# Order of the vector engine's start-up work (row statistics and the first preparation turns) in a hand-synchronised graph-attention plus mixture-of-experts kernel

A Trainium2 kernel in raw Bass, reviewed for correctness before it was run.

## The reference

~~~python
import numpy as np
import jax
import jax.numpy as jnp
def _softmax(x, axis=-1):
    return jax.nn.softmax(x, axis=axis)
def _gelu(x):
    return jax.nn.gelu(x, approximate=True)
def _silu(x):
    return jax.nn.silu(x)
def _sigmoid(x):
    return jax.nn.sigmoid(x)
def _layernorm(x, axis=-1, eps=1e-05):
    m = jnp.mean(x, axis=axis, keepdims=True)
    v = jnp.var(x, axis=axis, keepdims=True)
    return (x - m) / jnp.sqrt(v + eps)
def _scatter_add(tgt, idx, src, axis=0):
    return tgt.at[idx].add(src)
def _segment_sum(src, seg, n):
    return jax.ops.segment_sum(src, seg, n)
kernel_name = 'mk_adj_ffn_d1_adj_r2_ece151'
def setup_inputs(seed: int=0):
    np.random.seed(seed)
    _w = jnp.asarray
    def _rec_inputs():
        import jax
        import jax.numpy as jnp
        _gk = jax.random.key(seed)
        x = -0.0005207 + 1.001 * jax.random.normal(jax.random.fold_in(_gk, 1), (4096, 128), jnp.float32)
        _a = jax.random.bernoulli(jax.random.fold_in(_gk, 2), 0.00195312, (4096, 4096))
        adj = _a.astype(jnp.int32)
        return (x, adj)
    x, adj = _rec_inputs()
    def _L0_gnn_setup():
        import jax, jax.numpy as jnp
        import numpy as np
        N, D, H = (4096, 128, 128)
        KEEP_RATIO = 0.5
        TEMP = 1.0
        COS_EPS = 0.0001
        NEG = -9000000000000000.0
        def _cos_normalize(x):
            n = jnp.linalg.norm(x, axis=-1, keepdims=True)
            return x / jnp.maximum(n, COS_EPS)
        key = jax.random.key(seed)
        k1, k2, k3, k4 = jax.random.split(key, 4)
        features = jax.random.normal(k1, (N, D), dtype=jnp.float32)
        adj = jax.random.randint(k2, (N, N), 0, 2, dtype=jnp.int32)
        Wq = jax.random.normal(k3, (H, D), dtype=jnp.float32) * 0.001
        Wk = jax.random.normal(k4, (H, D), dtype=jnp.float32) * 0.001
        return {'features': features, 'adj': adj, 'Wq': Wq, 'Wk': Wk}
    _L0_gnn_all = _L0_gnn_setup()
    _L0_gnn_in = {k: v for k, v in _L0_gnn_all.items() if k in ('Wq', 'Wk')}
    del _L0_gnn_all
    def _L0_ffn_setup():
        import jax, jax.numpy as jnp
        import numpy as np
        D_MODEL = 128
        EXPERT_DIM = 256
        NUM_EXPERTS = 8
        TOP_K = 2
        SEQ_LEN = 1024
        BATCH = 2
        key = jax.random.key(seed)
        ks = jax.random.split(key, 8)
        s = 0.02
        x = jax.random.normal(ks[0], (SEQ_LEN, BATCH, D_MODEL), dtype=jnp.float32)
        Wg = jax.random.normal(ks[1], (D_MODEL, NUM_EXPERTS), dtype=jnp.float32) * s
        bg = jax.random.normal(ks[2], (NUM_EXPERTS,), dtype=jnp.float32) * s
        bias = jnp.zeros((NUM_EXPERTS,), dtype=jnp.float32)
        W1 = jax.random.normal(ks[3], (NUM_EXPERTS, D_MODEL, EXPERT_DIM), dtype=jnp.float32) * s
        b1 = jax.random.normal(ks[4], (NUM_EXPERTS, EXPERT_DIM), dtype=jnp.float32) * s
        W2 = jax.random.normal(ks[5], (NUM_EXPERTS, EXPERT_DIM, D_MODEL), dtype=jnp.float32) * s
        b2 = jax.random.normal(ks[6], (NUM_EXPERTS, D_MODEL), dtype=jnp.float32) * s
        return {'x': x, 'Wg': Wg, 'bg': bg, 'bias': bias, 'W1': W1, 'b1': b1, 'W2': W2, 'b2': b2}
    _L0_ffn_all = _L0_ffn_setup()
    _L0_ffn_in = {k: v for k, v in _L0_ffn_all.items() if k in ('Wg', 'bg', 'bias', 'W1', 'b1', 'W2', 'b2')}
    del _L0_ffn_all
    return {'x': x, 'adj': adj, 'L0_gnn_Wq': _L0_gnn_in['Wq'], 'L0_gnn_Wk': _L0_gnn_in['Wk'], 'L0_ffn_Wg': _L0_ffn_in['Wg'], 'L0_ffn_bg': _L0_ffn_in['bg'], 'L0_ffn_bias': _L0_ffn_in['bias'], 'L0_ffn_W1': _L0_ffn_in['W1'], 'L0_ffn_b1': _L0_ffn_in['b1'], 'L0_ffn_W2': _L0_ffn_in['W2'], 'L0_ffn_b2': _L0_ffn_in['b2']}
def reference(x, adj, L0_gnn_Wq, L0_gnn_Wk, L0_ffn_Wg, L0_ffn_bg, L0_ffn_bias, L0_ffn_W1, L0_ffn_b1, L0_ffn_W2, L0_ffn_b2):
    import jax
    import jax.numpy as jnp
    def _L0_gnn_ref(features, adj, Wq, Wk):
        import jax, jax.numpy as jnp
        import numpy as np
        N, D, H = (4096, 128, 128)
        KEEP_RATIO = 0.5
        TEMP = 1.0
        COS_EPS = 0.0001
        NEG = -9000000000000000.0
        def _cos_normalize(x):
            n = jnp.linalg.norm(x, axis=-1, keepdims=True)
            return x / jnp.maximum(n, COS_EPS)
        Qn = _cos_normalize(features @ Wq.T)
        Kn = _cos_normalize(features @ Wk.T)
        raw_att = Kn @ Qn.T
        att = jnp.where(adj > 0, raw_att, NEG) * TEMP
        att = jax.nn.softmax(att, axis=1)
        prop_fea = att @ features
        adj_mask = (jnp.sum(adj, axis=1) > 0).astype(features.dtype)[:, None]
        prop_fea = adj_mask * prop_fea + (1.0 - adj_mask) * features
        return (1.0 - KEEP_RATIO) * prop_fea + KEEP_RATIO * features
    def _L0_ffn_ref(x, Wg, bg, bias, W1, b1, W2, b2):
        import jax, jax.numpy as jnp
        import numpy as np
        D_MODEL = 128
        EXPERT_DIM = 256
        NUM_EXPERTS = 8
        TOP_K = 2
        SEQ_LEN = 1024
        BATCH = 2
        x_flat = x.reshape(-1, D_MODEL)
        gate_logits = x_flat @ Wg + bg + bias
        topk_vals, topk_idx = jax.lax.top_k(gate_logits, TOP_K)
        topk_w = jax.nn.softmax(topk_vals, axis=-1)
        combine = (jax.nn.one_hot(topk_idx, NUM_EXPERTS, dtype=x.dtype) * topk_w[..., None]).sum(axis=1)
        h = jax.nn.relu(jnp.einsum('td,edh->teh', x_flat, W1) + b1)
        y = jnp.einsum('teh,ehd->ted', h, W2) + b2
        out = jnp.einsum('ted,te->td', y, combine)
        return out.reshape(x.shape)
    x = x + _L0_gnn_ref(_layernorm(x, axis=-1), adj, L0_gnn_Wq, L0_gnn_Wk)
    x = x + _L0_ffn_ref(_layernorm(x, axis=-1)[None], L0_ffn_Wg, L0_ffn_bg, L0_ffn_bias, L0_ffn_W1, L0_ffn_b1, L0_ffn_W2, L0_ffn_b2)[0]
    return x
_drawn_inputs = setup_inputs
def setup_inputs(seed=0):
    import zlib
    import numpy as np
    out = dict(_drawn_inputs(seed))
    spreads = {'L0_ffn_bias': (0.0, 0.418)}
    factors = {'L0_gnn_Wq': 25.468,
     'L0_gnn_Wk': 25.715,
     'L0_ffn_bg': 8.0,
     'L0_ffn_W1': 2.852,
     'L0_ffn_b1': 28.162,
     'L0_ffn_b2': 5.85}
    for name, (base, spread) in spreads.items():
        noise = np.random.default_rng([zlib.crc32(name.encode()), seed]).standard_normal(out[name].shape)
        drawn = base * np.exp(spread * noise) if base else spread * noise
        out[name] = jnp.asarray(drawn.astype(out[name].dtype))
    for name, factor in factors.items():
        out[name] = (out[name] * factor).astype(out[name].dtype)
    return out
~~~

## The kernel before

This version deadlocked:

~~~text
DeadlockException: Deadlock detected!
simulate(): machine quiescent with 32 timeline(s) still parked — deadlock:
  core 0 I-1261: parked on DeviceAcquire { device: Engine { engine: PE, component: WAIT_STAGE }, role: OTHER, parts: DeviceParts { mask: 65535, mode: 0 } }
  core 0 I-1261: parked on SemWait { wait: SyncWait { sync_type: semaphore, id: 119, ant_name: Some("xc_ok"), wait_mode: sem_ge_imm, wait_value: Some(3), wait_reg: None }, receive_overhead_ns: 29 }
  core 0 I-1262: parked on DeviceAcquire { device: Engine { engine: PE, component: WAIT_STAGE }, role: OTHER, parts: DeviceParts { mask: 65535, mode: 0 } }
  core 0 I-1263: parked on DeviceAcquire { device: Engine { engine: PE, component: WAIT_STAGE }, role: OTHER, parts: DeviceParts { mask: 65535, mode: 0 } }
  core 0 I-1264: parked on DeviceAcquire { device: Engine { engine: PE, component: WAIT_STAGE }, role: OTHER, parts: DeviceParts { mask: 65535, mode: 0 } }
  core 0 I-1266: parked on DeviceAcquire { device: Engine { engine: PE, component: WAIT_STAGE }, role: OTHER, parts: DeviceParts { mask: 65535, mode: 0 } }
  core 0 I-158: parked on SemWait { wait: SyncWait { sync_type: semaphore, id: 117, ant_name: Some("st_ok"), wait_mode: sem_ge_imm, wait_value: Some(4), wait_reg: None }, receive_overhead_ns: 35 }
  core 0 I-160: parked on DeviceAcquire { device: Engine { engine: Pool, component: WAIT_STAGE }, role: OTHER, parts: DeviceParts { mask: 65535, mode: 0 } }
[cut]
~~~

~~~python
from contextlib import ExitStack
import concourse.bass as bass
from concourse import mybir
F32 = mybir.dt.float32
F16 = mybir.dt.float16
BF16 = mybir.dt.bfloat16
I32 = mybir.dt.int32
ALU = mybir.AluOpType
ACT = mybir.ActivationFunctionType
AX_X = mybir.AxisListType.X
P = 128
SUB = 4
PAIR = 2
AHEAD = 4
RING = 8
LN_EPS = 1e-5
COS_EPS = 1e-4
W_SCALE = 64.0
UNIT_SCALE = 256.0
MASK = -float(2 ** 30)
TINY = 1e-30
LEAST = 1.2e-38
def gnn_moe_layer(nc, x, adj, Wq, Wk, Wg, bg, bias, W1, b1, W2, b2, out):
    N, D = x.shape
    E_N, _, F = W1.shape
    T = N // P
    CH = SUB * P
    C = N // CH
    SW = PAIR * P
    S = N // SW
    QS = 4
    QW = QS * SW
    NQ = N // QW
    FB = F // P
    B = E_N * FB
    LAG = 2
    MID, LATE = S // 2, 3 * S // 4
    PREP = 4
    PIECES = 8
    SC = 1.0 / (UNIT_SCALE * UNIT_SCALE)
    assert B == S and D == P and FB == PAIR
    with ExitStack() as ctx:
        def sb(name, shape, dt):
            return ctx.enter_context(nc.sbuf_tensor(name, shape, dt))
        def ps(name, shape, dt):
            return ctx.enter_context(nc.psum_tensor(name, shape, dt))
        def sem(name):
            return ctx.enter_context(nc.semaphore(name))
        base = sb("base", [P, T, D], F32)
        xn = sb("xn", [P, T, D], F32)
        xa = sb("xa", [P, T, D + 1], F16)
        xl = sb("xl", [P, T, D], BF16)
        kqh = sb("kqh", [P, 2, N], F16)
        kql = sb("kql", [P, 2, N], BF16)
        adj_in = sb("adj_in", [P, 2, SUB, QW], I32)
        noedge = sb("noedge", [P, RING, SUB, SW], BF16)
        e_f = sb("e_f", [P, 2, PAIR * CH], F32)
        e_h = sb("e_h", [P, 2, PAIR * CH], F16)
        e_l = sb("e_l", [P, 2, PAIR * CH], BF16)
        w1h = sb("w1h", [P, E_N * F], F16)
        w1l = sb("w1l", [P, E_N * F], BF16)
        w2h = sb("w2h", [P, B * D], F16)
        w2l = sb("w2l", [P, B * D], BF16)
        w1_in = sb("w1_in", [P, E_N * F], F32)
        w2_in = sb("w2_in", [P, B * D], F32)
        wkq_in = sb("wkq_in", [P, 2, D], F32)
        wkqh = sb("wkqh", [P, 2 * D], F16)
        wkql = sb("wkql", [P, 2 * D], BF16)
        wg = sb("wg", [P, E_N], F32)
        wgh = sb("wgh", [P, E_N], F16)
        wgl = sb("wgl", [P, E_N], BF16)
        gb = sb("gb", [P, 2, E_N], F32)
        b1_in = sb("b1_in", [B, P], F32)
        b1c = sb("b1c", [P, B], F32)
        b2_in = sb("b2_in", [E_N, 3, D], F32)
        b2_s = sb("b2_s", [E_N, 3, D], BF16)
        b2_p = sb("b2_p", [3, E_N, D], BF16)
        ones3 = sb("ones3", [3, P], BF16)
        zero1 = sb("zero1", [1, 2 * D], F16)
        ident = sb("ident", [P, P], F32)
        ident_h = sb("ident_h", [P, P], F16)
        ident_b = sb("ident_b", [P, P], BF16)
        mask_i = sb("mask_i", [P, P], BF16)
        half = sb("half", [P, T], F32)
        least = sb("least", [P, E_N, E_N], F32)
        st = sb("st", [P, T, 6], F32)
        mv = sb("mv", [P, T, 2], F32)
        veps = sb("veps", [P, T], F32)
        rstd = sb("rstd", [P, T], F32)
        xc = sb("xc", [P, 2, SUB, D], F32)
        xth = sb("xth", [P, 2, CH], F16)
        xtl = sb("xtl", [P, 2, CH], BF16)
        ss = sb("ss", [P, 2, SUB * 2], F32)
        rn = sb("rn", [P, 2, SUB * 2], F32)
        den = sb("den", [P, 2, SUB], F32)
        self_w = sb("self_w", [P, SUB], F32)
        lg = sb("lg", [P, SUB, E_N], F32)
        diff = sb("diff", [P, SUB, E_N, E_N], F32)
        rank = sb("rank", [P, SUB, E_N], F32)
        top = sb("top", [P, 2, SUB], F32)
        pe_ = sb("gate_e", [P, SUB, E_N], F32)
        cw = sb("cw", [P, 2, SUB, E_N], F32)
        kn, kch, kcl = e_f, e_h, e_l
        sq = noedge[:, AHEAD:].rearrange("p (u r) s j -> p u (r s j)", u=2).bitcast(F32)
        h_f = w1_in[:, 0:2 * CH].rearrange("p (u n) -> p u n", u=2)
        h_h = w1_in[:, 2 * CH:3 * CH].bitcast(F16).rearrange("p (u n) -> p u n", u=2)
        h_l = w1_in[:, 3 * CH:4 * CH].bitcast(BF16).rearrange("p (u n) -> p u n", u=2)
        x2h, x2l = kqh[:, 0, :], kql[:, 0, :]
        ps_s = ps("ps_s", [P, 2, PAIR * CH], F32)
        ps_o = ps("ps_o", [P, SUB, 2 * P], F32)
        ps_z = ps("ps_z", [P, CH], F32)
        ps_y = ps("ps_y", [P, SUB, D], F32)
        kq_rows = [ps_s[:, 0, :], ps_o[:].rearrange("p s d -> p (s d)")]
        y_of = [ps_y[:], ps_o[:, 0:2, :].rearrange("p s (h d) -> p (s h) d", d=D)]
        x_in = [sem(f"x_in{i}") for i in range(4)]
        w_in = sem("w_in")
        wff_in = sem("wff_in")
        adj_s = [sem("adj_in0"), sem("adj_in1")]
        b2_moved = sem("b2_moved")
        out_s = sem("out_s")
        k_set = sem("k_set")
        k_ok = sem("k_ok")
        wt_ps = sem("wt_ps")
        w_h = sem("w_h")
        w_l = sem("w_l")
        wff_h = sem("wff_h")
        b2_ok = sem("b2_ok")
        st_ok = sem("st_ok")
        rs_ok = sem("rs_ok")
        xc_ok = sem("xc_ok")
        xa_ok = sem("xa_ok")
        xn_ok = sem("xn_ok")
        xl_ok = sem("xl_ok")
        xt_ps = sem("xt_ps")
        xth_ok = sem("xth_ok")
        xtl_ok = sem("xtl_ok")
        kq_ps = sem("kq_ps")
        sq_ok = sem("sq_ok")
        ss_ok = sem("ss_ok")
        rn_ok = sem("rn_ok")
        kn_ok = sem("kn_ok")
        kch_ok = sem("kch_ok")
        kcl_ok = sem("kcl_ok")
        kt_ps = sem("kt_ps")
        kth_ok = sem("kth_ok")
        ktl_ok = sem("ktl_ok")
        conv = sem("conv")
        s_ps = sem("s_ps")
        e_ok = sem("e_ok")
        eh_ok = sem("eh_ok")
        el_ok = sem("el_ok")
        pv = sem("pv")
        o_free = sem("o_free")
        l2_st = sem("l2_st")
        l2_rs = sem("l2_rs")
        l2_x = sem("l2_x")
        t_ps = sem("t_ps")
        t_h = sem("t_h")
        t_l = sem("t_l")
        g_ps = sem("g_ps")
        g_rd = sem("g_rd")
        g_d = sem("g_d")
        g_e = sem("g_e")
        z_ps = sem("z_ps")
        h_ok = sem("h_ok")
        hh_ok = sem("hh_ok")
        hl_ok = sem("hl_ok")
        y_ps = sem("y_ps")
        done = sem("done")
        block = ctx.enter_context(nc.Block())
        def tile(m, t):
            return m[:, bass.ds(t, 1), :].rearrange("p a d -> p (a d)")
        def piece(i, parts):
            k, n = divmod(i, PIECES // 2)
            w = E_N * F // (PIECES // 2)
            return parts[k], (w1_in, w2_in)[k], slice(n * w, (n + 1) * w)
        def exists(n):
            return not isinstance(n, int) or 0 <= n < C
        def turns(eng, lo, turn):
            for n in range(lo, 1):
                turn(n, n % 2)
            with eng.Fori(1, C - 4, 2) as n1:
                for k in range(2):
                    turn(n1 + k, 1 - k)
            for n in range(C - 3, C + 1):
                turn(n, n % 2)
        def chunk_loops(eng, chunk):
            chunk(0, False, False)
            chunk(1, False, False)
            with eng.Fori(LAG, C - 1) as c:
                chunk(c, True, False)
            chunk(C - 1, True, True)
        @block.sync
        def _(sp):
            for i in range(4):
                n = T // 4
                sp.dma_start(base[:, i * n:(i + 1) * n, :],
                             x.rearrange("(i t p) d -> i p t d", i=4, p=P)[i]).then_inc(x_in[i], 16)
            rows = adj.rearrange("(c s p) (q w) -> c q p s w", s=SUB, p=P, w=QW)
            def load_adj(c, q):
                sp.dma_start(adj_in[:, q % 2], rows[c, q]).then_inc(adj_s[q % 2], 16)
            sp.wait_ge(wff_in, 32)
            for q in range(NQ):
                if q >= 2:
                    sp.wait_ge(conv, QS * (q - 1))
                load_adj(0, q)
            with sp.Fori(1, C) as c:
                for q in range(NQ):
                    sp.wait_ge(conv, c * S + QS * (q - 1))
                    load_adj(c, q)
            with sp.Fori(0, C) as c:
                sp.wait_ge(done, c + 1)
                sp.dma_start(out.rearrange("(c s p) d -> c p s d", s=SUB, p=P)[c],
                             base[:, bass.ds(c * SUB, SUB), :]).then_inc(out_s, 16)
            sp.wait_ge(out_s, 16 * C)
        @block.gpsimd
        def _(pool):
            for m, v in ((ident, 0.0), (ident_h, 0.0), (ident_b, 0.0), (mask_i, 0.0), (half, -0.5),
                         (least, LEAST), (ones3, 1.0), (zero1, 0.0)):
                nc.gpsimd.memset(m[:], v).then_inc(k_set, 1)
            nc.gpsimd.memset(xa[:, :, D:D + 1], 2.0).then_inc(k_set, 1)
            pool.wait_ge(k_set, 9)
            for m, v in ((ident, 1.0), (ident_h, 1.0), (ident_b, 1.0), (mask_i, MASK)):
                nc.gpsimd.affine_select(out=m[:], in_=m[:], compare_op=ALU.not_equal, fill=v, base=0,
                                        pattern=[[-1, P]], channel_multiplier=1).then_inc(k_ok, 1)
            nc.gpsimd.affine_select(out=least[:], in_=least[:], compare_op=ALU.is_ge, fill=0.0, base=0,
                                    pattern=[[-1, E_N], [1, E_N]], channel_multiplier=0).then_inc(k_ok, 1)
            for i in range(4):
                pool.wait_ge(st_ok, i + 1)
                r = slice(i * T // 4, (i + 1) * T // 4)
                nc.gpsimd.tensor_tensor(rstd[:, r], veps[:, r], half[:, r], ALU.pow).then_inc(rs_ok, 1)
            def turn(n, u):
                if exists(n + 2):
                    pool.wait_ge(xa_ok, n + 3)
                    t = bass.ds((n + 2) * SUB, SUB)
                    nc.gpsimd.tensor_tensor(xl[:, t, :], xc[:, u], xa[:, t, 0:D], ALU.subtract).then_inc(xl_ok, 1)
                if exists(n + 1):
                    pool.wait_ge(ss_ok, n + 2)
                    nc.gpsimd.tensor_tensor(rn[:, 1 - u], ss[:, 1 - u], half[:, 0:2 * SUB], ALU.pow).then_inc(rn_ok, 1)
                if exists(n):
                    pool.wait_ge(kch_ok, n + 1)
                    nc.gpsimd.tensor_tensor(kcl[:, u], kn[:, u], kch[:, u], ALU.subtract).then_inc(kcl_ok, 1)
            turns(pool, -3, turn)
            with pool.Fori(0, C) as c:
                pool.wait_ge(l2_st, c + 1)
                nc.gpsimd.tensor_tensor(rstd[:, 0:SUB], veps[:, 0:SUB], half[:, 0:SUB], ALU.pow).then_inc(l2_rs, 1)
        @block.scalar
        def _(act):
            A = nc.scalar
            for dst, src in ((wkq_in[:, 0, :], Wk), (wkq_in[:, 1, :], Wq),
                             (b1_in[:], b1.rearrange("e (b f) -> (e b) f", f=P)), (wg[:], Wg),
                             (b2_in[:, 0, :], b2),
                             (gb[:, 0, :], bg.rearrange("(a e) -> a e", a=1).broadcast_to([P, E_N])),
                             (gb[:, 1, :], bias.rearrange("(a e) -> a e", a=1).broadcast_to([P, E_N]))):
                act.dma_start(dst, src).then_inc(w_in, 16)
            act.dma_start(w1_in[:].rearrange("p (e f) -> p e f", e=E_N),
                          W1.rearrange("e d f -> d e f")).then_inc(wff_in, 16)
            act.dma_start(w2_in[:].rearrange("p (g d) -> p g d", d=D),
                          W2.rearrange("e (b f) d -> f (e b) d", f=P)).then_inc(wff_in, 16)
            act.wait_ge(wt_ps, 1)
            A.activation(wkqh[:], ps_y[:, 0:2, :].rearrange("p a d -> p (a d)"), ACT.Copy, scale=W_SCALE).then_inc(w_h, 1)
            A.activation(b1c[:], ps_y[:, 2, 0:B], ACT.Copy)
            A.activation(wgh[:], wg[:], ACT.Copy, scale=W_SCALE).then_inc(w_h, 1)
            def turn(n, u):
                if exists(n):
                    act.wait_ge(kn_ok, n + 1)
                    if exists(n - 2):
                        act.wait_ge(kt_ps, n - 1)
                    A.activation(kch[:, u], kn[:, u], ACT.Copy).then_inc(kch_ok, 1)
                if exists(n - 1):
                    act.wait_ge(kt_ps, n)
                    A.activation(kqh[:, :, bass.ds((n - 1) * CH, CH)],
                                 ps_s[:, 1, 0:CH].bitcast(F16).rearrange("p (k i) -> p k i", k=2),
                                 ACT.Copy).then_inc(kth_ok, 1)
                if exists(n + 2):
                    act.wait_ge(kq_ps, n + 3)
                    A.activation(sq[:, u], kq_rows[u], ACT.Square).then_inc(sq_ok, 1)
                if exists(n + 3):
                    t = bass.ds((n + 3) * SUB, SUB)
                    act.wait_ge(xc_ok, n + 4)
                    A.activation(xa[:, t, 0:D], xc[:, 1 - u], ACT.Copy).then_inc(xa_ok, 1)
                    act.wait_ge(xt_ps, n + 4)
                    A.activation(xth[:, 1 - u], ps_z[:], ACT.Copy).then_inc(xth_ok, 1)
                    A.activation(xn[:, t, :], xc[:, 1 - u], ACT.Copy).then_inc(xn_ok, 1)
            turns(act, -3, turn)
            def exps(n, u, between=None):
                act.wait_ge(s_ps, n + 1)
                A.activation(e_f[:, u], ps_s[:, u], ACT.Exp, scale=SC).then_inc(e_ok, 1)
                if between:
                    between()
                act.wait_ge(e_ok, n + 1)
                A.activation(e_h[:, u], e_f[:, u], ACT.Copy).then_inc(eh_ok, 1)
            def hidden(m, p, u):
                act.wait_ge(z_ps, m + 1)
                A.activation(h_f[:, u], ps_z[:], ACT.Relu, scale=1.0 / W_SCALE, bias=b1c[:, bass.ds(p, 1)]).then_inc(h_ok, 1)
                act.wait_ge(h_ok, m + 1)
                A.activation(h_h[:, u], h_f[:, u], ACT.Copy).then_inc(hh_ok, 1)
            def weights_high(i):
                dst, src, r = piece(i, (w1h, w2h))
                act.wait_ge(wff_in, 32)
                A.activation(dst[:, r], src[:, r], ACT.Copy, scale=W_SCALE).then_inc(wff_h, 1)
            def transposed(c):
                act.wait_ge(t_ps, c + 1)
                A.activation(x2h[:, bass.ds(c * CH, CH)], ps_z[:], ACT.Copy).then_inc(t_h, 1)
            def gate(c):
                act.wait_ge(g_d, c + 1)
                A.activation(pe_[:], lg[:], ACT.Exp).then_inc(g_e, 1)
            exps(0, 0)
            def chunk(c, ffn, last):
                prep = not isinstance(c, int) or c > 0
                c_is_first = not prep
                for p in range(S):
                    u, n = p % 2, c * S + p
                    if ffn:
                        hidden((c - LAG) * B + p, p, u)
                    if not (last and p == S - 1):
                        if prep or p > 0:
                            act.wait_ge(el_ok, n)
                            act.wait_ge(pv, n)
                        exps(n + 1, 1 - u, (lambda: transposed(c - 1)) if prep and p == MID - 1 else None)
                    if c_is_first and 2 <= p < 2 + PIECES:
                        weights_high(p - 2)
                    if prep and p == LATE + 1:
                        gate(c - 1)
                    if c_is_first and p == S - 1:
                        act.wait_ge(b2_ok, 3)
                        for i in range(3):
                            act.dma_start(b2_p[i:i + 1], b2_s[:, i:i + 1, :]).then_inc(b2_moved, 16)
            chunk_loops(act, chunk)
            for g in range(LAG * E_N):
                c, e, v = C - LAG + g // E_N, g % E_N, g % 2
                if g < 2:
                    act.wait_ge(el_ok, C * S - 1 + g)
                    act.wait_ge(pv, C * S - 1 + g)
                for u in range(FB):
                    p = e * FB + u
                    m, w = c * B + p, slice(u * CH, (u + 1) * CH)
                    act.wait_ge(z_ps, m + 1)
                    if g >= 2:
                        act.wait_ge(hl_ok, m - 3)
                    A.activation(e_f[:, v, w], ps_s[:, v, w], ACT.Relu, scale=1.0 / W_SCALE,
                                 bias=b1c[:, p:p + 1]).then_inc(h_ok, 1)
                    act.wait_ge(h_ok, m + 1)
                    if g >= 2:
                        act.wait_ge(y_ps, m - 3)
                    A.activation(e_h[:, v, w], e_f[:, v, w], ACT.Copy).then_inc(hh_ok, 1)
                if g == PREP + 1:
                    transposed(C - 1)
                elif g == PREP + 3:
                    gate(C - 1)
        @block.tensor
        def _(pe):
            M = nc.tensor
            pe.wait_ge(k_ok, 5)
            pe.wait_ge(w_in, 7 * 16)
            for k in range(2):
                M.transpose(ps_y[:, k, :], wkq_in[:, k, :], ident[:])
            M.transpose(ps_y[:, 2, 0:B], b1_in[:], ident[0:B, 0:B]).then_inc(wt_ps, 1)
            def turn(n, u):
                if exists(n - 1):
                    pe.wait_ge(kcl_ok, n)
                    if exists(n - 2):
                        pe.wait_ge(kth_ok, n - 1)
                        pe.wait_ge(ktl_ok, n - 1)
                    for s in range(SUB):
                        for k in range(2):
                            i = slice((2 * s + k) * D, (2 * s + k + 1) * D)
                            w = slice((k * SUB + s) * P, (k * SUB + s + 1) * P)
                            M.transpose(ps_s[:, 1, 0:CH].bitcast(F16)[:, w], kch[:, 1 - u, i], ident_h[:])
                            mm = M.transpose(ps_s[:, 1, CH:2 * CH].bitcast(BF16)[:, w], kcl[:, 1 - u, i], ident_b[:])
                    mm.then_inc(kt_ps, 1)
                if exists(n + 2):
                    pe.wait_ge(xth_ok, n + 3)
                    pe.wait_ge(xtl_ok, n + 3)
                    for s in range(SUB):
                        o = kq_rows[u][:, s * 2 * D:(s + 1) * 2 * D]
                        t = slice(s * P, (s + 1) * P)
                        M.matmul(o, xth[:, u, t], wkqh[:], start=True, stop=False)
                        M.matmul(o, xth[:, u, t], wkql[:], start=False, stop=False)
                        mm = M.matmul(o, xtl[:, u, t], wkqh[:], start=False, stop=True)
                    mm.then_inc(kq_ps, 1)
                if exists(n + 3):
                    pe.wait_ge(xc_ok, n + 4)
                    for s in range(SUB):
                        mm = M.transpose(ps_z[:, s * P:(s + 1) * P], xc[:, 1 - u, s, :], ident[:])
                    mm.then_inc(xt_ps, 1)
            turn(-3, 1)
            pe.wait_ge(w_h, 1)
            pe.wait_ge(w_l, 1)
            turns(pe, -2, turn)
            pe.wait_ge(kth_ok, C)
            pe.wait_ge(ktl_ok, C)
            def scores(n, u):
                pe.wait_ge(conv, n + 1)
                p = n & (S - 1)
                ch = bass.ds(((n >> (S.bit_length() - 1)) & (C - 1)) * CH, CH)
                for b in range(PAIR):
                    o = ps_s[:, u, b * CH:(b + 1) * CH]
                    j = bass.ds(p * SW + b * P, P)
                    for s in range(SUB):
                        M.matmul(o[:, s * P:(s + 1) * P],
                                 noedge[:, bass.ds(n & (RING - 1), 1), s, b * P:(b + 1) * P].rearrange("p a j -> p (a j)"),
                                 mask_i[:], start=(s == 0), stop=False, skip_group_check=True)
                    M.matmul(o, kqh[:, 1, j], kqh[:, 0, ch], start=False, stop=False, skip_group_check=True)
                    M.matmul(o, kqh[:, 1, j], kql[:, 0, ch], start=False, stop=False, skip_group_check=True)
                    mm = M.matmul(o, kql[:, 1, j], kqh[:, 0, ch], start=False, stop=True, skip_group_check=True)
                mm.then_inc(s_ps, 1)
            def attend(n, p, u):
                pe.wait_ge(el_ok, n + 1)
                for b in range(PAIR):
                    j = p * PAIR + b
                    for s in range(SUB):
                        w = slice(b * CH + s * P, b * CH + (s + 1) * P)
                        M.matmul(ps_o[:, s, 0:D + 1], e_h[:, u, w], tile(xa, j), start=False, stop=False,
                                 skip_group_check=True)
                        M.matmul(ps_o[:, s, 0:D], e_h[:, u, w], tile(xl, j), start=False, stop=False,
                                 skip_group_check=True)
                        mm = M.matmul(ps_o[:, s, 0:D + 1], e_l[:, u, w], tile(xa, j), start=False, stop=True,
                                      skip_group_check=True)
                mm.then_inc(pv, 1)
            def hidden(m, c, p, dst):
                ch = bass.ds(c * CH, CH)
                f = bass.ds(p * P, P)
                M.matmul(dst, w1h[:, f], x2h[:, ch], start=True, stop=False)
                M.matmul(dst, w1h[:, f], x2l[:, ch], start=False, stop=False)
                M.matmul(dst, w1l[:, f], x2h[:, ch], start=False, stop=True).then_inc(z_ps, 1)
            def project(m, e, u, y=ps_y, parts=(h_h, h_l)):
                pe.wait_ge(hl_ok, m + 1)
                if u == 0:
                    M.matmul(y[:], ones3[:], b2_p[:, bass.ds(e, 1), :].broadcast_to([3, SUB, D]),
                             start=True, stop=False, skip_group_check=True)
                d = bass.ds((e * FB + u) * D, D)
                hi, lo = parts
                for s in range(SUB):
                    w = slice(s * P, (s + 1) * P)
                    M.matmul(y[:, s, :], hi[:, u, w], w2h[:, d], start=False, stop=False, skip_group_check=True)
                    M.matmul(y[:, s, :], hi[:, u, w], w2l[:, d], start=False, stop=False, skip_group_check=True)
                    mm = M.matmul(y[:, s, :], lo[:, u, w], w2h[:, d], start=False, stop=(u == FB - 1),
                                  skip_group_check=True)
                mm.then_inc(y_ps, 1)
            def transposes(c):
                pe.wait_ge(l2_x, c + 1)
                for s in range(SUB):
                    mm = M.transpose(ps_z[:, s * P:(s + 1) * P], xc[:, 0, s, :], ident[:])
                mm.then_inc(t_ps, 1)
            def gate(c):
                pe.wait_ge(t_l, c + 1)
                for s in range(SUB):
                    o = ps_z[:, s * E_N:(s + 1) * E_N]
                    i = bass.ds(c * CH + s * P, P)
                    M.matmul(o, x2h[:, i], wgh[:], start=True, stop=False)
                    M.matmul(o, x2h[:, i], wgl[:], start=False, stop=False)
                    mm = M.matmul(o, x2l[:, i], wgh[:], start=False, stop=True)
                mm.then_inc(g_ps, 1)
            def clear():
                for s in range(0, SUB, 2):
                    M.matmul(ps_o[:, s:s + 2, :], zero1[:, 0:P], zero1[:].unsqueeze(1).broadcast_to([1, 2, 2 * D]),
                             start=True, stop=True, skip_group_check=True)
            def left_blocks(g):
                c, e = C - LAG + g // E_N, g % E_N
                for u in range(FB):
                    p = e * FB + u
                    hidden(c * B + p, c, p, ps_s[:, g % 2, u * CH:(u + 1) * CH])
            scores(0, 0)
            scores(1, 1)
            def chunk(c, ffn, last):
                if not ffn:
                    def turn(p0, first=False):
                        for k in range(QS):
                            n = c * S + p0 + k
                            pe.wait_ge(e_ok, n + 1)
                            scores(n + 2, k % 2)
                            if first and k == 0:
                                if c > 0:
                                    pe.wait_ge(o_free, c)
                                clear()
                            attend(n, p0 + k, k % 2)
                    turn(0, first=True)
                    for lo, hi, prepare in ((QS, MID, transposes), (MID, LATE, gate), (LATE, S, None)):
                        with pe.Fori(lo, hi - QS + 1, QS) as p0:
                            turn(p0)
                        if prepare and c > 0:
                            prepare(c - 1)
                    return
                for p in range(S):
                    u, n, m = p % 2, c * S + p, (c - LAG) * B + p
                    if p == MID:
                        pe.wait_ge(t_l, c)
                    elif p == LATE:
                        pe.wait_ge(g_rd, c)
                    hidden(m, c - LAG, p, ps_z[:])
                    if not (last and p >= S - 2):
                        pe.wait_ge(e_ok, n + 1)
                        scores(n + 2, u)
                    if p == 0:
                        pe.wait_ge(o_free, c)
                        clear()
                    elif p == MID - 1:
                        pe.wait_ge(h_ok, m + 1)
                        transposes(c - 1)
                    elif p == LATE - 1:
                        pe.wait_ge(h_ok, m + 1)
                        gate(c - 1)
                    elif last and p >= S - 2:
                        pe.wait_ge(e_ok, n + 1)
                        left_blocks(p - (S - 2))
                    attend(n, p, u)
                    project(m, p // FB, u)
            chunk(0, False, False)
            chunk(1, False, False)
            pe.wait_ge(b2_moved, 48)
            pe.wait_ge(wff_h, PIECES)
            pe.wait_ge(w_l, 1 + PIECES)
            with pe.Fori(LAG, C - 1) as c:
                chunk(c, True, False)
            chunk(C - 1, True, True)
            for g in range(LAG * E_N):
                c, e, v = C - LAG + g // E_N, g % E_N, g % 2
                parts = [m[:, v, :].rearrange("p (u n) -> p u n", u=2) for m in (e_h, e_l)]
                for u in range(FB):
                    project(c * B + e * FB + u, e, u, y_of[v], parts)
                if g == PREP:
                    transposes(C - 1)
                elif g == PREP + 2:
                    gate(C - 1)
                if g + 2 < LAG * E_N:
                    left_blocks(g + 2)
        @block.vector
        def _(dve):
            V = nc.vector
            q_rows = T // 4
            def stats(i):
                dve.wait_ge(x_in[i], 16)
                for t in range(i * q_rows, (i + 1) * q_rows):
                    V.bn_stats(st[:, t, :], base[:, t, :])
                dve.drain()
                for t in range(i * q_rows, (i + 1) * q_rows):
                    V.bn_aggr(mv[:, t, :], st[:, t, :])
                dve.drain()
                r = slice(i * q_rows, (i + 1) * q_rows)
                V.tensor_scalar(veps[:, r], mv[:, r, 1], LN_EPS, None, ALU.add).then_inc(st_ok, 1)
            def turn(n, u):
                if exists(n):
                    dve.wait_ge(rn_ok, n + 1)
                    V.scalar_tensor_tensor(kn[:, u].rearrange("p (a d) -> p a d", d=D),
                                           kq_rows[u].rearrange("p (a d) -> p a d", d=D), UNIT_SCALE,
                                           rn[:, u].unsqueeze(2).broadcast_to([P, 2 * SUB, D]),
                                           ALU.mult, ALU.mult).then_inc(kn_ok, 1)
                if exists(n + 2):
                    dve.wait_ge(xth_ok, n + 3)
                    V.tensor_tensor(xtl[:, u], ps_z[:], xth[:, u], ALU.subtract).then_inc(xtl_ok, 1)
                if exists(n + 1):
                    dve.wait_ge(sq_ok, n + 2)
                    V.tensor_reduce(ss[:, 1 - u], sq[:, 1 - u].rearrange("p (a d) -> p a d", d=D), AX_X, ALU.add)
                    dve.drain()
                    V.tensor_scalar(ss[:, 1 - u], ss[:, 1 - u], (W_SCALE * COS_EPS) ** 2, None,
                                    ALU.max).then_inc(ss_ok, 1)
                if exists(n + 3):
                    if exists(n + 1):
                        dve.wait_ge(xn_ok, n + 2)
                        dve.wait_ge(xl_ok, n + 2)
                    for s in range(SUB):
                        t = (n + 3) * SUB + s
                        V.tensor_scalar(xc[:, 1 - u, s, :], tile(base, t), mv[:, bass.ds(t, 1), 0],
                                        rstd[:, bass.ds(t, 1)], ALU.subtract, ALU.mult)
                    dve.drain().then_inc(xc_ok, 1)
                if exists(n - 1):
                    dve.wait_ge(kt_ps, n)
                    V.tensor_copy(kql[:, :, bass.ds((n - 1) * CH, CH)],
                                  ps_s[:, 1, CH:2 * CH].bitcast(BF16).rearrange("p (k i) -> p k i", k=2)).then_inc(ktl_ok, 1)
            stats(0)
            stats(1)
            dve.wait_ge(rs_ok, 1)
            turn(-3, 1)
            dve.wait_ge(w_h, 2)
            V.scalar_tensor_tensor(wkql[:], ps_y[:, 0:2, :].rearrange("p a d -> p (a d)"), W_SCALE, wkqh[:],
                                   ALU.mult, ALU.subtract).then_inc(w_l, 1)
            V.scalar_tensor_tensor(wgl[:], wg[:], W_SCALE, wgh[:], ALU.mult, ALU.subtract)
            turn(-2, 0)
            stats(2)
            dve.wait_ge(rs_ok, 3)
            turn(-1, 1)
            stats(3)
            dve.wait_ge(rs_ok, 4)
            turns(dve, 0, turn)
            def convert(n, b, q):
                V.tensor_scalar(noedge[:, bass.ds(n & (RING - 1), 1)].rearrange("p a s j -> p (a s) j"),
                                adj_in[:, b, :, q * SW:(q + 1) * SW], 0, None, ALU.is_le).then_inc(conv, 1)
            def low(n, u):
                dve.wait_ge(eh_ok, n + 1)
                V.tensor_tensor(e_l[:, u], e_f[:, u], e_h[:, u], ALU.subtract).then_inc(el_ok, 1)
            def hidden(m, u):
                dve.wait_ge(hh_ok, m + 1)
                V.tensor_tensor(h_l[:, u], h_f[:, u], h_h[:, u], ALU.subtract).then_inc(hl_ok, 1)
            def gather(m, c, e, y=ps_y):
                dve.wait_ge(y_ps, m + 1)
                for s in range(SUB):
                    V.scalar_tensor_tensor(tile(base, c * SUB + s), y[:, s, :],
                                           cw[:, bass.ds(c & 1, 1), s, bass.ds(e, 1)].rearrange("p a e -> p (a e)"),
                                           tile(base, c * SUB + s), ALU.mult, ALU.add)
                dve.drain()
            def finish(c):
                dve.wait_ge(pv, (c + 1) * S)
                V.tensor_scalar(den[:, 0], ps_o[:, :, D], TINY, None, ALU.max)
                dve.drain()
                V.reciprocal(den[:, 1], den[:, 0])
                V.tensor_scalar(self_w[:], ps_o[:, :, D], 0.0, 0.5, ALU.is_le, ALU.mult)
                dve.drain()
                for s in range(SUB):
                    t = c * SUB + s
                    last = V.scalar_tensor_tensor(tile(base, t), ps_o[:, s, 0:D], den[:, 1, s:s + 1], tile(base, t),
                                                  ALU.mult, ALU.add)
                last.then_inc(o_free, 1)
            def residual(c):
                V.tensor_scalar(self_w[:], self_w[:], 0.5, None, ALU.add)
                dve.drain()
                for s in range(SUB):
                    t = c * SUB + s
                    V.scalar_tensor_tensor(tile(base, t), tile(xn, t), self_w[:, s:s + 1], tile(base, t),
                                           ALU.mult, ALU.add)
                dve.drain()
            def second_stats(c):
                for s in range(SUB):
                    V.bn_stats(st[:, s, :], tile(base, c * SUB + s))
                dve.drain()
                for s in range(SUB):
                    V.bn_aggr(mv[:, s, :], st[:, s, :])
                dve.drain()
                V.tensor_scalar(veps[:, 0:SUB], mv[:, 0:SUB, 1], LN_EPS, None, ALU.add).then_inc(l2_st, 1)
            def normalise(c):
                dve.wait_ge(l2_rs, c + 1)
                for s in range(SUB):
                    V.tensor_scalar(xc[:, 0, s, :], tile(base, c * SUB + s), mv[:, s, 0:1], rstd[:, s:s + 1],
                                    ALU.subtract, ALU.mult)
                dve.drain().then_inc(l2_x, 1)
            def transposed(c):
                dve.wait_ge(t_h, c + 1)
                ch = bass.ds(c * CH, CH)
                V.tensor_tensor(x2l[:, ch], ps_z[:], x2h[:, ch], ALU.subtract).then_inc(t_l, 1)
            def read_gate(c):
                dve.wait_ge(g_ps, c + 1)
                V.scalar_tensor_tensor(lg[:], ps_z[:, 0:SUB * E_N].rearrange("p (s e) -> p s e", e=E_N),
                                       1.0 / W_SCALE, gb[:, 0:1, :].broadcast_to([P, SUB, E_N]),
                                       ALU.mult, ALU.add).then_inc(g_rd, 1)
                dve.drain()
            def rank_gate(c):
                V.tensor_tensor(lg[:], lg[:], gb[:, 1:2, :].broadcast_to([P, SUB, E_N]), ALU.add)
                dve.drain()
                for s in range(SUB):
                    V.tensor_tensor(diff[:, s], lg[:, s:s + 1, :].broadcast_to([P, E_N, E_N]),
                                    lg[:, s, :].unsqueeze(2).broadcast_to([P, E_N, E_N]), ALU.subtract)
                V.tensor_reduce(top[:, 0], lg[:], AX_X, ALU.max)
                dve.drain()
                for s in range(SUB):
                    V.tensor_tensor(diff[:, s], diff[:, s], least[:], ALU.is_ge)
                V.tensor_tensor(lg[:], lg[:], top[:, 0].unsqueeze(2).broadcast_to([P, SUB, E_N]),
                                ALU.subtract).then_inc(g_d, 1)
                dve.drain()
                V.tensor_reduce(rank[:], diff[:], AX_X, ALU.add)
                dve.drain()
            def weigh(c):
                dve.wait_ge(g_e, c + 1)
                V.scalar_tensor_tensor(rank[:], rank[:], 2.0, pe_[:], ALU.is_lt, ALU.mult)
                dve.drain()
                V.tensor_reduce(top[:, 0], rank[:], AX_X, ALU.add)
                dve.drain()
                V.reciprocal(top[:, 1], top[:, 0])
                dve.drain()
                V.scalar_tensor_tensor(cw[:, bass.ds(c & 1, 1)].rearrange("p a s e -> p (a s) e"), rank[:],
                                       1.0 / W_SCALE, top[:, 1].unsqueeze(2).broadcast_to([P, SUB, E_N]),
                                       ALU.mult, ALU.mult)
                dve.drain()
            for n in range(AHEAD):
                if n == 0:
                    dve.wait_ge(adj_s[0], 16)
                convert(n, 0, n)
            low(0, 0)
            def b2_part(i):
                if i == 0:
                    V.tensor_scalar(b2_in[:, 0, :], b2_in[:, 0, :], W_SCALE, None, ALU.mult)
                    dve.drain()
                V.tensor_copy(b2_s[:, i, :], b2_in[:, i, :]).then_inc(b2_ok, 1)
                if i < 2:
                    dve.wait_ge(b2_ok, i + 1)
                    V.tensor_tensor(b2_in[:, i + 1, :], b2_in[:, i, :], b2_s[:, i, :], ALU.subtract)
                    dve.drain()
            def weights_low(i):
                (dst, hi), src, r = piece(i, ((w1l, w1h), (w2l, w2h)))
                dve.wait_ge(wff_h, i + 1)
                V.scalar_tensor_tensor(dst[:, r], src[:, r], W_SCALE, hi[:, r], ALU.mult, ALU.subtract).then_inc(w_l, 1)
            def chunk(c, ffn, last):
                prep = not isinstance(c, int) or c > 0
                for p in range(S):
                    u, n, m = p % 2, c * S + p, (c - LAG) * B + p
                    q, k = p // QS + 1, p % QS
                    if ffn:
                        hidden(m, u)
                    if prep and p == MID - 1:
                        transposed(c - 1)
                    if prep and p == LATE - 1:
                        read_gate(c - 1)
                    if not (last and q == NQ):
                        if k == 0:
                            dve.wait_ge(adj_s[q % 2], (((c * NQ + q) >> 1) + 1) * 16)
                        convert(n + AHEAD, q % 2, k)
                    if not (last and p == S - 1):
                        if prep or p > 0:
                            dve.wait_ge(pv, n)
                        low(n + 1, 1 - u)
                    if p == S - 1:
                        finish(c)
                    if ffn and u == 1:
                        gather(m, c - LAG, p // FB)
                    if prep and p in prepare:
                        prepare[p](c - 1)
                    if not prep and 3 <= p < 3 + PIECES:
                        weights_low(p - 3)
                    if not prep and LATE <= p < LATE + 3:
                        b2_part(p - LATE)
                if ffn:
                    dve.drain().then_inc(done, 1)
            prepare = {0: residual, 2: second_stats, 4: normalise, LATE: rank_gate, LATE + 2: weigh}
            chunk_loops(dve, chunk)
            def left_low(g):
                v = g % 2
                for u in range(FB):
                    w = slice(u * CH, (u + 1) * CH)
                    dve.wait_ge(hh_ok, (C - LAG) * B + g * FB + u + 1)
                    V.tensor_tensor(e_l[:, v, w], e_f[:, v, w], e_h[:, v, w], ALU.subtract).then_inc(hl_ok, 1)
            def left_gather(g):
                gather((C - LAG) * B + g * FB + FB - 1, C - LAG + g // E_N, g % E_N, y_of[g % 2])
            left_low(0)
            for g in range(LAG * E_N):
                if g + 1 < LAG * E_N:
                    left_low(g + 1)
                if g == PREP:
                    transposed(C - 1)
                left_gather(g)
                if g == 0:
                    residual(C - 1)
                elif g == 1:
                    second_stats(C - 1)
                elif g == 2:
                    normalise(C - 1)
                elif g == PREP + 2:
                    read_gate(C - 1)
                    rank_gate(C - 1)
                elif g == PREP + 3:
                    weigh(C - 1)
                if g % E_N == E_N - 1:
                    dve.drain().then_inc(done, 1)
_INS = ["x", "adj", "L0_gnn_Wq", "L0_gnn_Wk", "L0_ffn_Wg", "L0_ffn_bg", "L0_ffn_bias",
        "L0_ffn_W1", "L0_ffn_b1", "L0_ffn_W2", "L0_ffn_b2"]
_OUTS = [((4096, 128), "float32")]
def kernel(**inputs):
    import numpy as _np
    import concourse.bacc as _bacc
    from concourse import mybir as _mybir
    from concourse.bass_utils import run_bass_kernel_spmd as _run
    nc = _bacc.Bacc("TRN2", target_bir_lowering=False, num_devices=1)
    arrays, args = {}, []
    for name in _INS:
        a = _np.ascontiguousarray(inputs[name])
        arrays[f"in_{name}_dram"] = a
        args.append(nc.dram_tensor(f"in_{name}_dram", a.shape, _mybir.dt.from_np(a.dtype), kind="ExternalInput").ap())
    for i, (shape, dtype) in enumerate(_OUTS):
        dt = _mybir.dt.from_np(_np.dtype(dtype))
        args.append(nc.dram_tensor(f"out_{i}_dram", shape, dt, kind="ExternalOutput").ap())
    gnn_moe_layer(nc, *args)
    r = _run(nc, [arrays], core_ids=[0])
    got = tuple(r.results[0][f"out_{i}_dram"] for i in range(len(_OUTS)))
    return got[0]
~~~

## The change

The kernel fuses a layer norm, cosine-similarity graph attention, a second layer norm and a top-2 expert layer, with hand-written semaphores between five engines. The previous version stopped at start-up: the vector engine waited in its third preparation turn for `xl_ok` from the Pool engine, while Pool was still waiting for the fourth `st_ok`. This version computes all four quarters of the row statistics before that turn, and lets `turns(dve, -1, turn)` issue turn -1 along with the rest.

~~~diff
--- before.py
+++ after.py
@@ -577,13 +577,11 @@
                                    ALU.mult, ALU.subtract).then_inc(w_l, 1)
             V.scalar_tensor_tensor(wgl[:], wg[:], W_SCALE, wgh[:], ALU.mult, ALU.subtract)
             turn(-2, 0)
             stats(2)
-            dve.wait_ge(rs_ok, 3)
-            turn(-1, 1)
             stats(3)
             dve.wait_ge(rs_ok, 4)
-            turns(dve, 0, turn)
+            turns(dve, -1, turn)
             def convert(n, b, q):
                 V.tensor_scalar(noedge[:, bass.ds(n & (RING - 1), 1)].rearrange("p a s j -> p (a s) j"),
                                 adj_in[:, b, :, q * SW:(q + 1) * SW], 0, None, ALU.is_le).then_inc(conv, 1)
             def low(n, u):
~~~

## The check

The check is the build for the chip, then a run in the instruction-level simulator with its race detector on. The run must end, and the outputs must be finite and agree with the reference within bounds. The ways it can end:

A. it passes
B. a data race: two accesses to the same memory (SBUF, PSUM or DRAM) that nothing orders, a PSUM bank conflict among them
C. a semaphore race: a wait that different increments can meet, or an increment or clear that is not ordered with a wait and can change what the wait sees
D. deadlock or hang: instructions wait on each other for ever, whether the build finds the cycle, the simulator stops, or the run times out
E. NaN or inf turns up in an output or on the way
F. wrong values: finite, but they differ from the reference by more than the check allows
G. a read of memory that was never written or still holds another tile's data, or an access out of bounds
H. the build refuses the kernel: no space, an operand or instruction that the hardware rules do not allow, or a check of the builder such as low-precision accumulation
I. the chip stops the program with an error

## The review, before the run

Sizes: C = 8 chunks, S = B = 16 steps per chunk, LAG = 2, RING = 8, AHEAD = 4.

**The changed start-up.** Pool runs all four `rstd` powers before its turns, so `xl_ok` needs `st_ok` = 4. DVE now issues `stats(2)` and `stats(3)` before turn -1, where it first waits for `xn_ok` and `xl_ok` ≥ 1. Pool can therefore pass its loop. Turn -1 keeps u = (-1) % 2 = 1. Turns -3 and -2 need only tiles 0–7, which `rs_ok` ≥ 1 covers. The old cycle is gone.

**Preparation turns.**
- Every wait in turn n is met by an earlier position of turn n or by an earlier turn, on all four compute engines.
- `ps_z`: PE waits for `xth_ok` and `xtl_ok` of the previous chunk before it transposes again.
- `kq_rows[u]`: `xtl_ok` follows the DVE read of `kn` two chunks back.
- `ps_s[:, 1]`: guarded by `kth_ok` and `ktl_ok`. ACT and DVE read different banks of it.
- `xc`, `sq`, `ss`, `rn`, `kn`, `kch`, `kcl`: each reuse is ordered by a wait.
- `sq` lies in ring slots 4–7, while the first four converts use slots 0–3.

**Attention.**
- Converts total 4 + 128 - 4 = 128, which matches the last `scores` wait.
- `adj_s` has one semaphore per buffer, and each reload follows `conv`.
- `e_f`, `e_h` and `e_l` are reused after `el_ok` and `pv`.
- `clear()` waits for `o_free`, sets the written bits with zeros, and the later matmuls accumulate.
- Rows without an edge give 0 · 1e30 = 0, so no NaN arises.

**Expert layer, steady state.** `ps_z` is shared by hidden blocks, transposes and gates. `h_ok`, `t_l` and `g_rd` separate them, and `hl_ok` protects the next hidden write. `ps_y` is overwritten only after an `hl_ok` that follows the previous gather. The `cw` parity holds with LAG = 2. `done` reaches 8.

**Hand-over at the end of the last chunk: the least trusted place.** `hidden` on PE ends with `.then_inc(z_ps, 1)`, and ACT's `hidden` uses `act.wait_ge(z_ps, m + 1)`. This assumes that PE produces blocks in the order of m. In `chunk(C - 1, True, True)`, m = 80 + p, and PE does this:

- p = 14: `hidden` for m = 94 raises `z_ps` to 95. Then `left_blocks(p - (S - 2))` issues m = 96 and 97 into `ps_s[:, 0]`, raising `z_ps` to 96 and 97.
- It then runs `attend` and `project(94)`, which waits for `hl_ok` ≥ 95.
- p = 15: only now does `hidden` for m = 95 write `ps_z`, raising `z_ps` to 98.

At p = 15 ACT waits for `z_ps` ≥ 96. Block 96, which lies in another tensor, already satisfies that. ACT then runs Relu on `ps_z` with no order against PE's write for m = 95.

The earlier ACT waits in step 14 cover only block 94, attention through step 125 and `s_ps` = 128. In the other direction, `hl_ok` ≥ 95 lets PE know only of ACT's read for m = 94. ACT's read and PE's write of the same PSUM bank are therefore unordered both ways. The Trainium skill (PSUM page) treats a PE write beside a ScalarE read of one bank and quadrant as a collision.

Without a detector, the likely outcome is a stale m = 94 block used for expert 7's second half in chunk 5.

The tail loop hides the fault. Its waits for m = 96 and 97 are late rather than early, and after `left_blocks(1)` the count is 100, in step again. Nothing hangs.

**Tail loop.** `e_f`/`e_h` reuse through `hl_ok` and `y_ps` at m - 3, `y_of` alternation, and the last chunk's transposes and gate all check out. All `z_ps` increments come from PE in a fixed order, so this is an under-count against data and not an ambiguous semaphore.

**Build.** The same instructions reached the simulator before, so a refusal is unlikely.

A 7%, B 78%, C 3%, D 5%, E 1%, F 4%, G 1%, H 0.5%, I 0.5%.

Forecast: B

## The result

The version failed with a data race.

~~~text
PsumBankConflict: PSUM bank conflict (core 0): Activation READ(ps_z) and the earlier PE WRITE(ps_z) both use PSUM bank 6, partitions 0-31, and nothing orders them: the earlier instruction is PE instruction #6707 and engine Activation is only synchronized with PE instructions through #6666. Two engines may not access one 2048-byte PSUM bank within the same 32-partition quadrant at the same time, reads included and whether or not their bytes overlap (here partitions 0-127 on PE and 0-127 on Activation): the bank is one single-ported RAM per partition and the hardware does not arbitrate. On trn2 the NEFF runs to completion and NRT reports TRAINIUM_NC_ERROR_TYPE_PSUM_COLLISION (NRT_EXEC_COMPLETED_WITH_ERR, code 1004), a colliding read can return corrupted data and a colliding Activation or DVE write is mostly dropped; measured for every pairing of a PE write, an Activation read or write and a DVE read or write in one block, clean across quadrants and across banks. Order the two with a semaphore wait, or put them on different banks. (neuron-cc's scheduler fences such pairs, in a pass concourse does not run; Tile serializes the accesses to each PSUM bank.)
Prior Instruction I-5018 :  PE Matmult out=[dt.float32@ps_z_set:[[512, 128], [1, 512]]] in=[dt.float16@kqh_set+2560:[[8192, 128], [1, 512]], dt.float16@w1h_set+1920:[[2048, 128], [1, 128]]] start_tensor_calc=True stop_tensor_calc=False tile_size=(128, 128) tile_position=(0, 0) 
Current Instruction I-1018 : ACT Activation wait:S[z_ps]>=96 out=[dt.float32@w1_in_set+512:[[2048, 128], [1, 512]]] in=[dt.float32@ps_z_set:[[512, 128], [1, 512]], dt.float32@b1c_set+15:[[16, 128], [1, 1]], 0.015625, 0] func=ActivationFunctionType.Relu  update:S[h_ok]++1
~~~

## The repair

A later version passed the same check. Against the failing version:

~~~diff
--- before.py
+++ after.py
@@ -162,6 +162,7 @@
         g_d = sem("g_d")
         g_e = sem("g_e")
         z_ps = sem("z_ps")
+        left_z = sem("left_z")
         h_ok = sem("h_ok")
         hh_ok = sem("hh_ok")
         hl_ok = sem("hl_ok")
@@ -335,7 +336,7 @@
                 for u in range(FB):
                     p = e * FB + u
                     m, w = c * B + p, slice(u * CH, (u + 1) * CH)
-                    act.wait_ge(z_ps, m + 1)
+                    act.wait_ge(left_z, g * FB + u + 1)
                     if g >= 2:
                         act.wait_ge(hl_ok, m - 3)
                     A.activation(e_f[:, v, w], ps_s[:, v, w], ACT.Relu, scale=1.0 / W_SCALE,
@@ -418,12 +419,12 @@
                         mm = M.matmul(ps_o[:, s, 0:D + 1], e_l[:, u, w], tile(xa, j), start=False, stop=True,
                                       skip_group_check=True)
                 mm.then_inc(pv, 1)
-            def hidden(m, c, p, dst):
+            def hidden(c, p, dst):
                 ch = bass.ds(c * CH, CH)
                 f = bass.ds(p * P, P)
                 M.matmul(dst, w1h[:, f], x2h[:, ch], start=True, stop=False)
                 M.matmul(dst, w1h[:, f], x2l[:, ch], start=False, stop=False)
-                M.matmul(dst, w1l[:, f], x2h[:, ch], start=False, stop=True).then_inc(z_ps, 1)
+                return M.matmul(dst, w1l[:, f], x2h[:, ch], start=False, stop=True)
             def project(m, e, u, y=ps_y, parts=(h_h, h_l)):
                 pe.wait_ge(hl_ok, m + 1)
                 if u == 0:
@@ -460,7 +461,7 @@
                 c, e = C - LAG + g // E_N, g % E_N
                 for u in range(FB):
                     p = e * FB + u
-                    hidden(c * B + p, c, p, ps_s[:, g % 2, u * CH:(u + 1) * CH])
+                    hidden(c, p, ps_s[:, g % 2, u * CH:(u + 1) * CH]).then_inc(left_z, 1)
             scores(0, 0)
             scores(1, 1)
             def chunk(c, ffn, last):
@@ -488,7 +489,7 @@
                         pe.wait_ge(t_l, c)
                     elif p == LATE:
                         pe.wait_ge(g_rd, c)
-                    hidden(m, c - LAG, p, ps_z[:])
+                    hidden(c - LAG, p, ps_z[:]).then_inc(z_ps, 1)
                     if not (last and p >= S - 2):
                         pe.wait_ge(e_ok, n + 1)
                         scores(n + 2, u)
~~~

## Which parts matter

Each of these was run through the same check:

- only the part of the repair at lines 165 to 165 (from `h_ok = sem("h_ok")`) of the failing version: failed with a data race, as before
- only the part of the repair at lines 426 to 426 (from `M.matmul(dst, w1l[:, f], x2h[:, ch], start=False, stop=True).then_inc(`) of the failing version: deadlocked ("DeadlockException: Deadlock detected! / simulate(): machine quiescent with 41 timeline(s) still parked — deadlock: /   core 0 I-246: parked on SemWait { wait: SyncWait { sync_type: semaphore, id: 143, ant_name: Some("l2_st"), wait_mode: sem_ge_reg, wait_value: None, wait_reg: Some("Pool_tmp_243") }, receive_overhead_ns: 35 }")
- the repair without its part at lines 338 to 338 (from `act.wait_ge(z_ps, m + 1)`) of the failing version: deadlocked ("DeadlockException: Deadlock detected! / simulate(): machine quiescent with 53 timeline(s) still parked — deadlock: /   core 0 I-1024: parked on SemWait { wait: SyncWait { sync_type: semaphore, id: 153, ant_name: Some("z_ps"), wait_mode: sem_ge_imm, wait_value: Some(97), wait_reg: None }, receive_overhead_ns: 8 }")

## Why

**The fault.** One semaphore counts hidden blocks that go to two different PSUM tensors, and PE does not produce them in the order in which ACT counts. Every PE `hidden` ends in `.then_inc(z_ps, 1)`, whatever `dst` is. ACT waits with `act.wait_ge(z_ps, m + 1)`, which is safe only if block m is among the first m + 1 increments.

In `chunk(C - 1, True, True)`, m = (7 - 2) * 16 + p = 80 + p. The increments come in this order:

| PE step | block | tensor | `z_ps` after |
|---|---|---|---|
| p = 14, `hidden` | 94 | `ps_z` | 95 |
| p = 14, `left_blocks(0)` | 96, 97 | `ps_s[:, 0]` | 96, 97 |
| p = 15, `hidden` | 95 | `ps_z` | 98 |
| p = 15, `left_blocks(1)` | 98, 99 | `ps_s[:, 1]` | 99, 100 |

ACT's read of block 95 waits for 96, which block 96 supplies.

**How the message comes about.** `b1c_set+15` and `w1h_set+1920` (15 * 128) both give p = 15. `kqh_set+2560` (5 * 512) gives chunk 5, so m = 95. After the matmul that raises `z_ps` to 96, PE issues:
- 3 matmuls of block 97;
- 24 in `attend`;
- 13 in `project(94)`;
- the first matmul of block 95.

That is 41 instructions, and 6707 - 6666 = 41. ACT's last ordered point, #6666, is therefore the end of block 96, and the write it meets is block 95.

The start-up lines that this version changed have no part in this. The run came past start-up to the last chunk. The offending lines stand unchanged in the earlier version, which stopped before reaching them.

**The repair.** Four places work together:
- `hidden` returns its last matmul instead of incrementing.
- The chunk's call adds `.then_inc(z_ps, 1)`.
- `left_blocks` adds `.then_inc(left_z, 1)`.
- ACT's tail waits for `left_z` at `g * FB + u + 1`.

Now `z_ps` counts blocks 0–95 only, so 96 can come from nothing but block 95. `left_z` runs from 1 to 32 in the order of the tail's waits. This cures the fault: the wait now orders the write before the read. Dropping the parameter `m` from `hidden` is tidying, since its body never used it.

**The runs of parts agree.**
- Declaring `left_z` alone changes nothing; the race stays.
- Removing the increment at line 426 alone leaves `z_ps` without any increment. DVE's `hidden` at p = 0 of chunk 2 needs `hh_ok`, which follows ACT's `z_ps` wait. DVE's `second_stats` comes later, at p = 2. Pool, parked on `l2_st`, would then wait for that. The register-held wait value is not printed, so this step is read from the code.
- Without line 338, `z_ps` ends at 96, and ACT's first tail wait still asks for 96 + 1 = 97. That is the printed value.

**Not settled.** No run omits the two call-site increments one at a time. Keeping one counter and issuing block 95 before `left_blocks(0)` was not run. What values the failing version would have produced is not shown.

## On a chip

Yes, it can do harm there: nothing makes ACT wait for block 95, so it may read the old block or a partial sum. If the accesses overlap, the Trainium skill's page "PSUM — Partial Sum Buffer" gives a collision error (status 1004) and mostly wrong data for the reader. This rests on that page and the code; no chip run is shown.

## The review in hindsight

The review forecast the right letter and the right pair of instructions. The deciding step was to list PE's increments of `z_ps` in issue order around `left_blocks(p - (S - 2))`. It then set that list against ACT's `z_ps` ≥ 96 at p = 15, where "Block 96, which lies in another tensor, already satisfies that". The tool's operands and its synchronised-through number bear this out.

It also saw why the tail does not hang: the counts are late there, not early, and back in step at 100. It cleared the changed start-up lines, and the run did get past them.

One statement goes beyond the evidence. It calls a stale m = 94 block the likely outcome without a detector. The message lists the first matmul of block 95 as the earlier access, so in the simulator's order that write preceded the read. A partial or complete sum of block 95 is open as well.

## What to carry to other kernels

When one semaphore counts results that go to different buffers, write down the producer's increments in its real issue order and set them against each wait. Do this above all where a loop hands over to a tail and work is issued early. A wait for a count proves by itself only that so many increments came, so where the producer does not issue in the order in which the waits count, give each stream its own counter, and move its increments and waits together: here moving the increments without the tail's wait deadlocked. After a start-up deadlock is removed, review the later code that no run had reached.
